# A change to a kernel

A Trainium2 kernel in raw Bass for eight cores. Each change is traced through the code before it is run; then its result is given, and at the end why.

## The inputs

From the reference program:

~~~python
kernel_name = 'mk_recurrent_d1_jaxref_1024_0d6967'
def setup_inputs(seed: int = 0):
    np.random.seed(seed)
    _w = jnp.asarray
    def _L0_attn_setup():
        import jax, jax.numpy as jnp
        import numpy as np
        import math
        D_MODEL = 1024
        N_HEADS = 16
        D_HEAD = D_MODEL // N_HEADS
        DECAY_MAX = 0.99
        LN_EPS = 1e-05
        def _decay_mask(S):
            i = jnp.arange(S, dtype=jnp.float32)[:, None]
            j = jnp.arange(S, dtype=jnp.float32)[None, :]
            diff = i - j
            return jnp.where(diff >= 0, jnp.power(jnp.float32(DECAY_MAX), diff), 0.0)
        key = jax.random.key(seed)
        ks = jax.random.split(key, 12)
        B, S = (2, 2048)
        x = jax.random.normal(ks[0], (B, S, D_MODEL), dtype=jnp.float32)
        def w(k):
            return jax.random.normal(k, (D_MODEL, D_MODEL), dtype=jnp.float32) * 0.02
        return {'x': x, 'Wq': w(ks[1]), 'bq': jnp.zeros((D_MODEL,), jnp.float32), 'Wk': w(ks[2]), 'bk': jnp.zeros((D_MODEL,), jnp.float32), 'Wv': w(ks[3]), 'bv': jnp.zeros((D_MODEL,), jnp.float32), 'Wg': w(ks[4]), 'bg': jnp.zeros((D_MODEL,), jnp.float32), 'Wo': w(ks[5]), 'bo': jnp.zeros((D_MODEL,), jnp.float32), 'gamma': jnp.ones((D_MODEL,), jnp.float32), 'beta': jnp.zeros((D_MODEL,), jnp.float32)}
    _L0_attn_in = _L0_attn_setup()
    def _L0_ffn_setup():
        import jax, jax.numpy as jnp
        import numpy as np
        N_EMBD = 1024
        N_STATE = 4096
        key = jax.random.key(seed)
        k_x, k_w1, k_b1, k_w2, k_b2 = jax.random.split(key, 5)
        x = jax.random.normal(k_x, (4, 2048, N_EMBD), dtype=jnp.float32)
        w1 = jax.random.normal(k_w1, (N_EMBD, N_STATE), dtype=jnp.float32) * (1.0 / np.sqrt(N_EMBD))
        b1 = jax.random.normal(k_b1, (N_STATE,), dtype=jnp.float32) * 0.02
        w2 = jax.random.normal(k_w2, (N_STATE, N_EMBD), dtype=jnp.float32) * (1.0 / np.sqrt(N_STATE))
        b2 = jax.random.normal(k_b2, (N_EMBD,), dtype=jnp.float32) * 0.02
        return {'x': x, 'w1': w1, 'b1': b1, 'w2': w2, 'b2': b2}
    _L0_ffn_in = _L0_ffn_setup()
    _d = {
        "L0_attn_x": _L0_attn_in["x"],
        "L0_attn_Wq": _L0_attn_in["Wq"],
        "L0_attn_bq": _L0_attn_in["bq"],
        "L0_attn_Wk": _L0_attn_in["Wk"],
        "L0_attn_bk": _L0_attn_in["bk"],
        "L0_attn_Wv": _L0_attn_in["Wv"],
        "L0_attn_bv": _L0_attn_in["bv"],
        "L0_attn_Wg": _L0_attn_in["Wg"],
        "L0_attn_bg": _L0_attn_in["bg"],
        "L0_attn_Wo": _L0_attn_in["Wo"],
        "L0_attn_bo": _L0_attn_in["bo"],
        "L0_attn_gamma": _L0_attn_in["gamma"],
        "L0_attn_beta": _L0_attn_in["beta"],
        "L0_ffn_w1": _L0_ffn_in["w1"],
        "L0_ffn_b1": _L0_ffn_in["b1"],
        "L0_ffn_w2": _L0_ffn_in["w2"],
        "L0_ffn_b2": _L0_ffn_in["b2"],
    }
    _x0 = _d["L0_attn_x"]
    _d["L0_attn_x"] = jax.random.normal(jax.random.fold_in(jax.random.key(seed), 1), (2, 8192, 1024), dtype=_x0.dtype)
    del _x0
    return _d
~~~

## The kernel

This version passes the check below. Parts that the changes do not touch are left out, as marked.

~~~python
import numpy as np
import ml_dtypes
from contextlib import ExitStack
import concourse.bass as bass
import concourse.mybir as mybir
from concourse.bass_utils import run_bass_kernel_spmd
F32 = mybir.dt.float32
BF16 = mybir.dt.bfloat16
I32 = mybir.dt.int32
AF = mybir.ActivationFunctionType
ALU = mybir.AluOpType
D = 0.99
SEG = 2048
PRE = 3072
CH = 128
NC = SEG // CH
NPT = PRE // 128
NPP = NPT // 2
TS = 10
NSL = 8
DM = 1024
NDM = DM // 128
NH, DH = 16, 64
NP = NH // 2
DFF = 4096
NDH = DFF // 128
EPS = 1e-5
MAGIC = 0x5f3759df
D128 = float(D ** 128)
NGF = 4
UN = [(q, 0, 512) for q in range(2 * NC - 1)] + [(2 * NC - 1, b0, w) for b0, w in
                                                 ((0, 256), (256, 128), (384, 128))]
UG = [0, 8, 16, 24, 34]
C_SQ, C_SUM, C_KD, C_EPS, C_BQ, C_BK, C_B1, C_MH, C_TRI, C_ID = 0, 26, 27, 28, 29, 37, 45, 77, 78, 206
C_IS = C_ID + 64
NCC = C_IS + NPT + 2
def build_nc():
    nc = bass.Bass("TRN2", target_bir_lowering=False, dynamic_dma_scratch_size=8192)
    xseg = nc.dram_tensor("xseg", [128, NC * DM], F32, kind="ExternalInput")
    cxp = nc.dram_tensor("cxp", [128, NCC + NPT * DM], F32, kind="ExternalInput")
    xpre = cxp[:, NCC:NCC + NPT * DM]
    Wq = nc.dram_tensor("Wq", [128, NDM * DM], F32, kind="ExternalInput")
    Wk = nc.dram_tensor("Wk", [128, NDM * DM], F32, kind="ExternalInput")
    Wv = nc.dram_tensor("Wv", [128, NDM * DM], F32, kind="ExternalInput")
    Wg = nc.dram_tensor("Wg", [128, NDM * DM], F32, kind="ExternalInput")
    Wo = nc.dram_tensor("Wo", [128, NDM * DM], F32, kind="ExternalInput")
    w1 = nc.dram_tensor("w1", [128, NDH * DM], F32, kind="ExternalInput")
    w2 = nc.dram_tensor("w2", [128, NDH * DM], F32, kind="ExternalInput")
    bkv = nc.dram_tensor("bkv", [128, 2 * DM], F32, kind="ExternalInput")
    bgb = nc.dram_tensor("bgb", [128, 3 * DM], F32, kind="ExternalInput")
    bob = nc.dram_tensor("bob", [128, DM], F32, kind="ExternalInput")
    b2b = nc.dram_tensor("b2b", [128, DM], F32, kind="ExternalInput")
    out = nc.dram_tensor("out", [SEG, DM], F32, kind="ExternalOutput")
    s_scr = nc.dram_tensor("s_scr", [SEG, DM], F32, kind="Internal")
    w1b = nc.dram_tensor("w1b", [128, 24 * DM], BF16, kind="Internal")
    w2b = nc.dram_tensor("w2b", [128, NDH * DM], BF16, kind="Internal")
    st = ExitStack()
    def SB(name, shape, dtype):
        return st.enter_context(nc.sbuf_tensor(name, shape, dtype))
    def PS(name, n):
        return st.enter_context(nc.psum_tensor(name, [128, n], F32))
    def SEM(name):
        return st.enter_context(nc.semaphore(name))
    WW = SB("WW", [128, 41056], BF16)
    W3 = WW[:, 0:24576]
    WGO = WW[:, 24576:40960]
    WXH = WW[:, 16384:16384 + 1028 * NPT].rearrange("p (j n) -> p j n", n=1028)
    W1A = SB("W1A", [128, 8192], BF16)
    xnT = SB("xnT", [128, 16384], BF16)
    AB = SB("AB", [128, 16384], BF16)
    CHB = SB("CHB", [128, 2 * NCC + 16384], BF16)
    cS = CHB[:, 0:2 * NCC].bitcast(F32)
    HB = CHB[:, 2 * NCC:2 * NCC + 16384]
    EB = SB("EB", [128, 5120], F32)
# ... lines 75 to 88 left out
    tri4 = cS[:, C_TRI:C_TRI + 128].unsqueeze(1).broadcast_to([128, 4, 128])
    def Wv_(dm, c0, n): return W3[:, 1024 * dm + c0:1024 * dm + c0 + n]
    def Wk_(dm, c0, n): return W3[:, 8192 + 1024 * dm + c0:8192 + 1024 * dm + c0 + n]
    def Wq_(dm, c0, n): return W3[:, 16384 + 1024 * dm + c0:16384 + 1024 * dm + c0 + n]
    def Wg_(dm, c0, n): return WGO[:, 1024 * dm + c0:1024 * dm + c0 + n]
    def Wo_(dm, c0, n): return WGO[:, 8192 + 1024 * dm + c0:8192 + 1024 * dm + c0 + n]
    def XH(j, c0, n):
        return WW[:, 16384 + 1028 * j + c0:16384 + 1028 * j + c0 + n]
    def MS(at, c0, n): return W1A[:, 1024 * at + c0:1024 * at + c0 + n]
    def w1_(k, dm):
        if k < 8:
            return W1A[:, 1024 * k + 128 * dm:1024 * k + 128 * dm + 128]
        return W3[:, 1024 * (k - 8) + 128 * dm:1024 * (k - 8) + 128 * dm + 128]
    def w2_(lt, c0, n):
        if lt < 16:
            return WGO[:, 1024 * lt + c0:1024 * lt + c0 + n]
        return AB[:, 1024 * (lt - 16) + c0:1024 * (lt - 16) + c0 + n]
    def xnT_(dm, t0, n):
        return xnT[:, 2048 * dm + t0:2048 * dm + t0 + n]
# ... lines 108 to 116 left out
    GG = AB[:, 14336:16384].bitcast(F32)
    xg = [HB[:, 4096:6144].bitcast(F32), HB[:, 6144:8192].bitcast(F32)]
    bkd = HB[:, 8192:9216]
    bvB = HB[:, 9216:10240]
    bgS = HB[:, 10240:12288].bitcast(F32)
    gmS = HB[:, 12288:14336].bitcast(F32)
    btS = HB[:, 14336:16384].bitcast(F32)
    tS = EB[:, 0:1024]
    sstg = [EB[:, 1024:2048], AB[:, 12288:14336].bitcast(F32)]
    As = EB[:, 2048:2560].bitcast(BF16)
    AsT = EB[:, 2560:3072].bitcast(BF16)
    AsT3 = AsT.rearrange("p (d n) -> p d n", n=128)
    S = EB[:, 3072:3584]
    S3 = S.rearrange("p (h n) -> p h n", n=64)
    Sbd = EB[:, 3584:4096].bitcast(BF16)
    Sbd3 = Sbd.rearrange("p (h n) -> p h n", n=128)
    boS = EB[:, 4096:5120]
    xpb = ([HB[:, 0:4096].bitcast(F32), HB[:, 4096:8192].bitcast(F32)]
           + [AB[:, 4096 * k:4096 * k + 4096].bitcast(F32) for k in range(4)]
           + [EB[:, 0:2048], EB[:, 2048:4096]]
           + [xnT[:, 4096 * k:4096 * k + 4096].bitcast(F32) for k in range(4)])
    TP = [AB[:, 10240 + 1024 * k:11264 + 1024 * k] for k in range(6)] + [
        EB[:, 0:512].bitcast(BF16), EB[:, 512:1024].bitcast(BF16)]
    zS = sstg[0]
    mB = As
    PX = AB[:, 0:1540].bitcast(F32)
    b2S = EB[:, 3072:4096]
    zF = [EB[:, 0:512], EB[:, 512:1024]]
    thF = [EB[:, 2048:2560], EB[:, 2560:3072]]
    sF = [EB[:, 4096:4608], EB[:, 4608:5120]]
    xF = [EB[:, 1024:1536], EB[:, 1536:2048]]
    ring = [PS("ring%d" % k, 512) for k in range(4)]
    psc = PS("psc", 1024)
    pR = PS("pR", 1024)
    ringb = [k[:, :].bitcast(BF16) for k in ring]
    bank = [ring[0][:, :], ring[1][:, :], ring[2][:, :], ring[3][:, :],
            psc[:, 0:512], psc[:, 512:1024], pR[:, 0:512], pR[:, 512:1024]]
    (U_K0, U_K1, U_TE, U_TO, U_G0, U_G1, U_V0, U_V1, U_Q0, U_Q1, U_KT, U_O0, U_O1) = range(13)
    def slot(i, u):
        return (13 * i + u) % 4
    def hslot(k):
        return (13 * NC + (k + 6 if k < 2 else k + 7 if k < 3 else k + 9 if k < 6
                           else k + 10 if k < 7 else k + 12)) % 4
    l_bkv, l_bg, l_bo = SEM("bkv_in"), SEM("bgb_in"), SEM("bo_in")
    l_b2 = SEM("b2_in")
    l_xt1 = [SEM("xpre_tile%d_in" % k) for k in range(NSL)]
    l_xp = [SEM("xpre_pair%d_in" % k) for k in range(NSL // 2, NPP)]
    l_xs = [SEM("xseg0_in"), SEM("xseg1_in")]
    l_wv, l_wk, l_wq, l_wg, l_wo = (SEM("wv_in"), SEM("wk_in"), SEM("wq_in"), SEM("wg_in"),
                                    SEM("wo_in"))
    l_w1a, l_w1c, l_w2c = SEM("w1a_in"), SEM("w1_cast"), SEM("w2_cast")
    l_w1r, l_w2g, l_w2o, l_w2h = SEM("w1r_in"), SEM("w2g_in"), SEM("w2o_in"), SEM("w2h_in")
    l_ss = [SEM("s0_stored"), SEM("s1_stored")]
    l_x = [SEM("x0_in"), SEM("x1_in")]
    l_s = [SEM("s0_in"), SEM("s1_in")]
    l_out = [SEM("out0_stored"), SEM("out1_stored")]
    p_x = SEM("m37_begun")
    p_m = SEM("m_summed")
    p_tr = SEM("m_transposed")
    p_z = SEM("z_summed")
    p_tp = SEM("tp_summed")
    p_s0 = SEM("s0_summed")
    p_k, p_v, p_q, p_g = SEM("k_summed"), SEM("v_summed"), SEM("q_summed"), SEM("g_summed")
    p_o = SEM("o_summed")
    p_sc, p_pv = SEM("scores_summed"), SEM("retained_summed")
    p_su = SEM("su_summed")
    p_kt, p_xt, p_at = SEM("k_transposed"), SEM("xn_transposed"), SEM("as_transposed")
    p_h, p_y = SEM("h_summed"), SEM("y_summed")
    d_ch = SEM("dve_chain")
    d_ve = SEM("variances")
    d_ln = SEM("xseg_stats")
    d_cb = SEM("cb_ready")
    d_pe = SEM("dve_prefix_evicted")
    d_zs, d_tp = SEM("z_ready"), SEM("tp_evicted")
    d_bk = SEM("bkd_ready")
    d_k, d_v, d_g = SEM("k_ready"), SEM("v_ready"), SEM("g_evicted")
    d_m = SEM("masked")
    d_su = SEM("state_ready")
    d_t, d_as = SEM("centred"), SEM("as_ready")
    d_z, d_u, d_w, d_o = SEM("z_evicted"), SEM("u_step"), SEM("w_step"), SEM("out_ready")
    a_xh = SEM("prefix_tiles")
    a_px = SEM("m37_kept")
    a_pe = SEM("act_prefix_evicted")
    a_xn, a_xt, a_at = SEM("xn_ready"), SEM("xnT_ready"), SEM("asT_ready")
    a_q, a_kt, a_sb, a_sig, a_o = (SEM("q_ready"), SEM("kt_ready"), SEM("sbd_ready"),
                                   SEM("sigmoid_ready"), SEM("o_evicted"))
    a_h, a_th = SEM("gelu_ready"), SEM("tanh_ready")
    g_nw = SEM("scale_step")
    g_xs = SEM("prefix_scales")
    g_ms, g_mb = SEM("zeroed"), SEM("mb_ready")
    g_gg, g_gb, g_s = SEM("gg_ready"), SEM("gb_ready"), SEM("s_ready")
    def sp_prog(e):
        e.dma_start(out=CHB[:, 0:2 * NCC + 2048].bitcast(F32), in_=cxp[:, 0:NCC + 1024]
                    ).then_inc(l_xt1[0], 16)
        for j in range(1, NSL):
            e.dma_start(out=xpb[j // 2][:, 1024 * (j % 2):1024 * (j % 2) + 1024],
                        in_=xpre[:, 1024 * j:1024 * j + 1024]).then_inc(l_xt1[j], 16)
        for pr in range(NSL // 2, NPP):
            e.dma_start(out=xpb[pr], in_=xpre[:, 2048 * pr:2048 * pr + 2048]
                        ).then_inc(l_xp[pr - NSL // 2], 16)
        def x_chunk(c):
            e.dma_start(out=xg[c % 2], in_=xseg[:, 1024 * c:1024 * c + 1024]
                        ).then_inc(l_xs[c % 2], 16)
        e.wait_ge(a_xh, 4)
        e.wait_ge(l_wv, 16)
        x_chunk(0)
        x_chunk(1)
        e.wait_ge(a_xn, 1)
        x_chunk(2)
        for i in range(NC + 2):
            if i + 3 < NC:
                e.wait_ge(a_xn, i + 2)
                x_chunk(i + 3)
            if i == NC - 1:
                e.wait_ge(p_q, 2 * NC)
                e.wait_ge(l_w1c, 16 * 6)
                e.dma_start(out=W3[:, :], in_=w1b[:, :]).then_inc(l_w1r, 16)
            if i == NC:
                e.wait_ge(p_g, 2 * NC)
                e.wait_ge(l_w2c, 16 * 8)
                e.dma_start(out=WGO[:, 0:8192], in_=w2b[:, 0:8192]).then_inc(l_w2g, 16)
            if i >= 2:
                o = i - 2
                e.wait_ge(g_s, o + 1)
                e.dma_start(out=s_scr[128 * o:128 * o + 128, :], in_=sstg[o % 2]).then_inc(l_ss[o % 2], 16)
        e.wait_ge(d_as, NC)
        e.wait_ge(p_pv, 4 * NC)
        e.wait_ge(l_ss[1], 8 * NC)
        e.dma_start(out=AB[:, :], in_=w2b[:, 16384:32768]).then_inc(l_w2h, 16)
        e.wait_ge(p_o, 2 * NC)
        e.dma_start(out=WGO[:, 8192:16384], in_=w2b[:, 8192:16384]).then_inc(l_w2o, 16)
        e.wait_ge(a_sb, 2 * NC)
        e.dma_start(out=b2S, in_=b2b[:, :]).then_inc(l_b2, 16)
        e.wait_ge(l_ss[0], 8 * NC)
        def again(q):
            n, c0 = q // 2, 512 * (q % 2)
            e.dma_start(out=xF[q % 2], in_=xseg[:, 1024 * n + c0:1024 * n + c0 + 512]
                        ).then_inc(l_x[q % 2], 16)
            e.dma_start(out=sF[q % 2], in_=s_scr[128 * n:128 * n + 128, c0:c0 + 512]
                        ).then_inc(l_s[q % 2], 16)
        again(0)
        again(1)
        for u, (q, b0, w) in enumerate(UN):
            n, c0 = q // 2, 512 * (q % 2) + b0
            e.wait_ge(d_o, u + 1)
            e.dma_start(out=out[128 * n:128 * n + 128, c0:c0 + w], in_=zF[q % 2][:, b0:b0 + w]
                        ).then_inc(l_out[q % 2], 16)
            if q + 2 < 2 * NC:
                again(q + 2)
        e.wait_ge(l_out[0], 16 * NC)
        e.wait_ge(l_out[1], 16 * (NC + 2))
    def pool_prog(e):
        e.wait_ge(l_xt1[0], 16)
        def scale(j):
            e.wait_ge(d_ve, j + 1)
            e.tensor_scalar(rs[:, j:j + 1], mvp[:, 2 * j + 1:2 * j + 2], EPS,
                            cS[:, C_IS + j:C_IS + j + 1], ALU.add, ALU.mult).then_inc(g_nw, 1)
            e.wait_ge(g_nw, 2 * j + 1)
            e.tensor_tensor(scA[:, j:j + 1], rs[:, j:j + 1], cS[:, C_MH:C_MH + 1],
                            ALU.pow).then_inc(g_nw, 1)
            e.wait_ge(g_nw, 2 * j + 2)
            e.tensor_scalar(biA[:, j:j + 1], mvp[:, 2 * j:2 * j + 1], -1.0, scA[:, j:j + 1],
                            ALU.mult, ALU.mult).then_inc(g_xs, 1)
        for j in range(NPT):
            scale(j)
            if j == NPT - 7:
                e.dma_start(out=W3[:, 0:8192], in_=Wv[:, :]).then_inc(l_wv, 16)
        e.dma_start(out=HB[:, 8192:10240], in_=bkv[:, :]).then_inc(l_bkv, 16)
        e.dma_start(out=W3[:, 8192:16384], in_=Wk[:, :]).then_inc(l_wk, 16)
        e.wait_ge(a_xh, 16)
        e.memset(Sbd, 0.0).then_inc(g_ms, 1)
        e.wait_ge(g_ms, 1)
        e.wait_ge(p_m, 8)
        e.wait_ge(d_pe, 6)
        e.wait_ge(a_pe, 4)
        e.tensor_copy(mB.rearrange("p (d n) -> p d n", n=128),
                      mcol[:, :].unsqueeze(2).broadcast_to([128, NDM, 128])).then_inc(g_mb, 1)
        e.dma_start(out=W3[:, 16384:24576], in_=Wq[:, :]).then_inc(l_wq, 16)
        e.dma_start(out=WGO[:, 0:8192], in_=Wg[:, :]).then_inc(l_wg, 16)
        e.dma_start(out=HB[:, 10240:16384].bitcast(F32), in_=bgb[:, :]).then_inc(l_bg, 16)
        e.dma_start(out=WGO[:, 8192:16384], in_=Wo[:, :]).then_inc(l_wo, 16)
        e.dma_start(out=boS, in_=bob[:, :]).then_inc(l_bo, 16)
        scale(NPT)
        scale(NPT + 1)
        e.wait_ge(p_tp, 8)
        e.dma_start(out=W1A[:, :], in_=w1[:, 0:8192]).then_inc(l_w1a, 16)
        e.wait_ge(l_bg, 16)
        e.wait_ge(g_ms, 1)
        for i in range(1, NC + 2):
            a, o = i - 1, i - 2
            if a < NC:
                e.wait_ge(a_sig, 2 * a + 2)
                if a >= 1:
                    e.wait_ge(d_t, a)
                    e.wait_ge(g_gb, a)
                if o >= 1:
                    e.wait_ge(g_s, o)
                e.tensor_tensor(GG, Gb, gmS, ALU.mult).then_inc(g_gg, 1)
                e.wait_ge(g_gg, a + 1)
                e.tensor_tensor(Gb, Gb, btS, ALU.mult).then_inc(g_gb, 1)
            if 1 <= i <= 6:
                k = i - 1
                e.dma_start(out=w1b[:, 4096 * k:4096 * k + 4096],
                            in_=w1[:, 8192 + 4096 * k:12288 + 4096 * k]).then_inc(l_w1c, 16)
            elif i <= 14:
                k = i - 7
                e.dma_start(out=w2b[:, 4096 * k:4096 * k + 4096],
# ... lines 324 to 326 left out
                e.wait_ge(g_gb, min(a + 1, NC))
                if o == 0:
                    e.wait_ge(l_bo, 16)
                e.tensor_tensor(sstg[o % 2], sstg[o % 2], boS, ALU.add).then_inc(g_s, 1)
    def dve_prog(v):
        nch = [0]
        def step(ins):
            nch[0] += 1
            ins.then_inc(d_ch, 1)
        def after_step():
            v.wait_ge(d_ch, nch[0])
        def bn(src, k):
            step(v.bn_stats(bnst[:, 12 * k:12 * k + 6], src[:, 0:512]))
            step(v.bn_stats(bnst[:, 12 * k + 6:12 * k + 12], src[:, 512:1024]))
            after_step()
            step(v.bn_aggr(mv[:, 2 * k:2 * k + 2], bnst[:, 12 * k:12 * k + 12]))
        def rsqrt(cs):
            after_step()
            step(v.tensor_scalar(nY.bitcast(I32)[:, cs], vE.bitcast(I32)[:, cs], 1, -1,
                                 ALU.logical_shift_right, ALU.bitwise_xor))
            after_step()
            step(v.tensor_scalar(nY.bitcast(I32)[:, cs], nY.bitcast(I32)[:, cs], MAGIC + 1,
                                 None, ALU.add))
            for _ in range(2):
                after_step()
                step(v.tensor_tensor(nT[:, cs], nY[:, cs], nY[:, cs], ALU.mult))
                after_step()
                step(v.scalar_tensor_tensor(nT[:, cs], nT[:, cs], -0.5, vE[:, cs],
                                            ALU.mult, ALU.mult))
                after_step()
                step(v.scalar_tensor_tensor(nY[:, cs], nT[:, cs], 1.5, nY[:, cs],
                                            ALU.add, ALU.mult))
            after_step()
        v.memset(zz[:, :], 0.0).then_inc(d_zz, 1)
        v.memset(warm[:, :], 1.0).then_inc(d_wm, 1)
        def stats(j):
            k = j % 4
            if j >= NPT:
                v.wait_ge(l_xs[j - NPT], 16)
                src = xg[j - NPT]
            else:
                if j < NSL:
                    v.wait_ge(l_xt1[j], 16)
                elif j % 2 == 0:
                    v.wait_ge(l_xp[(j - NSL) // 2], 16)
                src = xpb[j // 2][:, 1024 * (j % 2):1024 * (j % 2) + 1024]
            step(v.bn_stats(bnst[:, 12 * k:12 * k + 6], src[:, 0:512]))
            step(v.bn_stats(bnst[:, 12 * k + 6:12 * k + 12], src[:, 512:1024]))
            after_step()
            v.bn_aggr(mvp[:, 2 * j:2 * j + 2], bnst[:, 12 * k:12 * k + 12]).then_inc(d_ve, 1)
        for j in range(NPT):
            stats(j)
            if j == 0:
                v.wait_ge(l_xt1[0], 16)
                v.tensor_copy(WXH[:, :, 1024:1025], cS[:, C_SQ:C_SQ + NPT].unsqueeze(2)
                              ).then_inc(d_cb, 1)
        v.wait_ge(p_m, 1)
        v.tensor_copy(MS(0, 0, 512), bank[0]).then_inc(d_pe, 1)
        v.wait_ge(p_m, 2)
        v.tensor_copy(MS(1, 128, 448), bank[2][:, 0:448])
        v.tensor_copy(MS(4, 512, 64), bank[2][:, 448:512]).then_inc(d_pe, 1)
        v.wait_ge(p_m, 5)
        v.tensor_copy(MS(5, 640, 384), bank[6][:, 0:384])
        v.tensor_copy(mcol[:, 5:6], bank[6][:, 384:385])
        v.tensor_copy(MS(6, 768, 126), bank[6][:, 385:511]).then_inc(d_pe, 1)
        v.wait_ge(p_m, 6)
        v.tensor_copy(MS(2, 256, 380), bank[4][:, 0:380])
        v.tensor_copy(MS(6, 894, 130), bank[4][:, 380:510])
        v.tensor_copy(mcol[:, 6:7], bank[4][:, 510:511]).then_inc(d_pe, 1)
        v.wait_ge(p_m, 8)
        v.wait_ge(a_px, 2)
        v.tensor_tensor(MS(7, 896, 128), bank[1][:, 321:449], PX[:, 641:769], ALU.add)
        v.tensor_tensor(MS(3, 704, 320), bank[1][:, 0:320], PX[:, 320:640], ALU.add
                        ).then_inc(d_pe, 1)
        v.tensor_tensor(mcol[:, 3:4], bank[1][:, 320:321], PX[:, 640:641], ALU.add)
        v.tensor_tensor(mcol[:, 7:8], bank[1][:, 449:450], PX[:, 769:770], ALU.add)
        v.tensor_tensor(MS(3, 384, 320), bank[0][:, 0:320], PX[:, 0:320], ALU.add
# ... lines 404 to 439 left out
        psc3 = psc[:, :].rearrange("p (h n) -> p h n", n=128)
        def K(c):
            for ns in range(2):
                v.wait_ge(p_k, 2 * c + ns + 1)
                if c == 0:
                    v.wait_ge(d_bk, 1)
                if c >= 2:
                    v.wait_ge(p_su, 2 * (c - 1))
                v.scalar_tensor_tensor(Kt[c % 2][:, 512 * ns:512 * ns + 512],
                                       ring[slot(c, U_K0 + ns)][:, :], cS[:, C_KD:C_KD + 1],
                                       bkd[:, 512 * ns:512 * ns + 512], ALU.mult, ALU.add
                                       ).then_inc(d_k, 1)
        def V(c, ns):
            v.wait_ge(p_v, 2 * c + ns + 1)
            if c >= 2:
                v.wait_ge(p_su, 2 * (c - 1))
            v.tensor_tensor(Vb[c % 2][:, 512 * ns:512 * ns + 512], ring[slot(c, U_V0 + ns)][:, :],
                            bvB[:, 512 * ns:512 * ns + 512], ALU.add).then_inc(d_v, 1)
        def G(c, ns):
            if ns == 0 and c >= 1:
                v.wait_ge(d_as, c)
            v.wait_ge(p_g, 2 * c + ns + 1)
            if c == 0:
                v.wait_ge(l_bg, 16)
            v.tensor_tensor(Gb[:, 512 * ns:512 * ns + 512], ring[slot(c + 1, U_G0 + ns)][:, :],
                            bgS[:, 512 * ns:512 * ns + 512], ALU.add).then_inc(d_g, 1)
        def mask(a, b):
            v.wait_ge(p_sc, 4 * a + b + 1)
            if a >= 1:
                v.wait_ge(p_pv, 4 * (a - 1) + b + 1)
            v.tensor_tensor(Pb[b].rearrange("p (h n) -> p h n", n=128),
                            [psc, pR][b // 2][:, 512 * (b % 2):512 * (b % 2) + 512].rearrange(
                                "p (h n) -> p h n", n=128),
                            tri4, ALU.mult).then_inc(d_m, 1)
        def r_stats(a, ns):
            v.wait_ge(p_pv, 4 * a + 2 * ns + 2)
            step(v.bn_stats(bnst[:, 108 + 6 * ns:114 + 6 * ns], psc[:, 512 * ns:512 * ns + 512]))
        def x_stats(c):
            v.wait_ge(l_xs[c % 2], 16 * (c // 2 + 1))
            bn(xg[c % 2], 8)
            after_step()
            step(v.tensor_scalar(vE[:, 8:9], mv[:, 17:18], EPS, None, ALU.add))
        def x_scale(c):
            cs = slice(NPT + c, NPT + c + 1)
            step(v.tensor_copy(scA[:, cs], nY[:, 8:9]))
            v.scalar_tensor_tensor(biA[:, cs], mv[:, 16:17], -1.0, nY[:, 8:9],
                                   ALU.mult, ALU.mult).then_inc(d_ln, 1)
        def r_scale(k):
            after_step()
            step(v.bn_aggr(mv[:, 18:20], bnst[:, 108:120]))
            after_step()
            step(v.tensor_tensor(vE[:, 9:10], mv[:, 19:20], cS[:, C_EPS:C_EPS + 1], ALU.add))
            rsqrt(slice(k, 10))
        def state(a):
            for hh in range(2):
                r0 = 64 * hh
                v.wait_ge(p_su, 2 * a + 2)
                v.wait_ge(a_sb, 2 * a + 2)
                v.scalar_tensor_tensor(S3[r0:r0 + 64], S3[r0:r0 + 64], D128,
                                       pR3[r0:r0 + 64, :, r0:r0 + 64], ALU.mult, ALU.add
                                       ).then_inc(d_su, 1)
        def late(a):
            v.wait_ge(g_gg, a + 1)
            v.scalar_tensor_tensor(tS, psc[:, :], mv[:, 18:19], GG, ALU.subtract, ALU.mult
                                   ).then_inc(d_t, 1)
            v.wait_ge(d_t, a + 1)
            v.wait_ge(g_gb, a + 1)
            if a >= 1:
                v.wait_ge(p_at, a)
            v.scalar_tensor_tensor(As, tS, nY[:, 9:10], Gb, ALU.mult, ALU.add
                                   ).then_inc(d_as, 1)
        K(0)
        v.wait_ge(p_s0, 1)
        after_step()
        for hh in range(2):
            r0 = 64 * hh
            v.tensor_tensor(S3[r0:r0 + 64], S3[r0:r0 + 64], psc3[r0:r0 + 64, :, r0:r0 + 64],
                            ALU.add).then_inc(d_su, 1)
        V(0, 0)
        V(0, 1)
        x_stats(2)
        rsqrt(slice(8, 9))
        x_scale(2)
        for i in range(1, NC + 1):
            a = i - 1
            if i < NC:
                K(i)
            for b in range(4):
                mask(a, b)
            G(a, 0)
            G(a, 1)
            if i < NC:
                V(i, 0)
            r_stats(a, 0)
            r_stats(a, 1)
            if i < NC:
                V(i, 1)
                state(a)
            if i + 2 < NC:
                x_stats(i + 2)
                r_scale(8)
                x_scale(i + 2)
            else:
                r_scale(9)
            late(a)
        v.wait_ge(l_b2, 16)
        for u, (q, b0, w) in enumerate(UN):
            z, th, sq, xq = [k[q % 2][:, b0:b0 + w] for k in (zF, thF, sF, xF)]
            c0 = 512 * (q % 2) + b0
            v.wait_ge(p_y, u + 1)
            if q >= 2:
                v.wait_ge(l_out[q % 2], 16 * (q // 2))
            v.tensor_tensor(z, bank[4 + u % 4][:, 0:w], b2S[:, c0:c0 + w], ALU.add).then_inc(d_z, 1)
            v.wait_ge(d_z, u + 1)
            v.wait_ge(l_s[q % 2], 16 * (q // 2 + 1))
            v.scalar_tensor_tensor(sq, z, 0.5, sq, ALU.mult, ALU.mult).then_inc(d_w, 1)
            v.wait_ge(d_w, u + 1)
            v.wait_ge(a_th, u + 1)
            v.scalar_tensor_tensor(th, th, 1.0, sq, ALU.add, ALU.mult).then_inc(d_u, 1)
            v.wait_ge(d_u, u + 1)
            v.wait_ge(l_x[q % 2], 16 * (q // 2 + 1))
            v.tensor_tensor(z, th, xq, ALU.add).then_inc(d_o, 1)
    def act_prog(a):
        def xnorm(c):
            if c < 2:
                a.wait_ge(g_xs, NPT + 2)
            else:
                a.wait_ge(d_ln, c - 1)
            if c >= 1:
                a.wait_ge(p_xt, c)
            a.activation(xnb, xg[c % 2], AF.Identity, bias=biA[:, NPT + c:NPT + c + 1],
                         scale=scA[:, NPT + c:NPT + c + 1]).then_inc(a_xn, 1)
        def xT(c):
            a.wait_ge(p_xt, c + 1)
            a.copy(xnT3[:, :, 128 * c:128 * c + 128],
                   ringb[slot(0, U_TO) if c else 0].rearrange("p (d n) -> p d n", n=128)
                   ).then_inc(a_xt, 1)
        def Q(c, half):
            a.wait_ge(p_q, 2 * c + half + 1)
            if c >= 2:
                a.wait_ge(p_pv, 4 * (c - 1))
            for f in range(4 * half, 4 * half + 4):
                k = a.activation(Qb[c % 2][:, 128 * f:128 * f + 128],
                                 ring[slot(c, [U_Q0, U_Q1][half])]
                                 [:, 128 * (f % 4):128 * (f % 4) + 128],
                                 AF.Identity, bias=cS[:, C_BQ + f:C_BQ + f + 1])
            k.then_inc(a_q, 1)
        def KT(c):
            a.wait_ge(p_kt, c + 1)
            if c >= 1:
                a.wait_ge(p_sc, 4 * c)
            a.copy(KTb, ringb[slot(c, U_KT if c else U_TE)]).then_inc(a_kt, 1)
        def sbd(c):
            a.wait_ge(d_su, 2 * c + 2)
            if c == 0:
                a.wait_ge(g_ms, 1)
            else:
                a.wait_ge(p_pv, 4 * c)
            for hh in range(2):
                r0 = 64 * hh
                a.activation(Sbd3[r0:r0 + 64, :, r0:r0 + 64], S3[r0:r0 + 64], AF.Copy,
                             scale=D128).then_inc(a_sb, 1)
        def sig(c):
            for ns in range(2):
                a.wait_ge(d_g, 2 * c + ns + 1)
                g = Gb[:, 512 * ns:512 * ns + 512]
                a.activation(g, g, AF.Sigmoid).then_inc(a_sig, 1)
        def turned(i):
            halves = [ringb[slot(i, U_TE)], ringb[slot(i, U_TO)]]
            if i + 1 < NC:
                a.wait_ge(p_xt, i + 2)
            if i >= 2:
                a.wait_ge(p_at, i - 1)
                if i >= 3:
                    a.wait_ge(p_o, 2 * (i - 2))
                for h in range(2):
                    k = a.copy(AsT3[:, :, 64 * h:64 * h + 64],
                               halves[h][:, 0:512].rearrange("p (d n) -> p d n", n=64))
                k.then_inc(a_at, 1)
            if i + 1 < NC:
                for h in range(2):
                    t0 = 128 * (i + 1) + 64 * h
                    k = a.copy(xnT3[:, :, t0:t0 + 64],
                               halves[h][:, 512:1024].rearrange("p (d n) -> p d n", n=64))
                k.then_inc(a_xt, 1)
        def asT(o, k):
            a.wait_ge(p_at, o + 1)
            if o >= 1:
                a.wait_ge(p_o, 2 * o)
            a.copy(AsT, ringb[k]).then_inc(a_at, 1)
        def O(o, ns, k):
            a.wait_ge(p_o, 2 * o + ns + 1)
            if o >= 2 and ns == 0:
                a.wait_ge(l_ss[o % 2], 16 * (o // 2))
            a.copy(sstg[o % 2][:, 512 * ns:512 * ns + 512], ring[k][:, :]).then_inc(a_o, 1)
        def gelu(g, lt):
            k = 32 * g + lt
            a.wait_ge(p_h, k + 1)
            if lt == 0 and g >= 1:
                a.wait_ge(p_y, 8 * g)
            if k == 8:
                a.wait_ge(d_g, 2 * NC)
                a.wait_ge(g_gb, NC)
            a.activation(HB[:, 512 * lt:512 * lt + 512], ring[hslot(k)][:, :], AF.Gelu,
                         bias=cS[:, C_B1 + lt:C_B1 + lt + 1]).then_inc(a_h, 1)
        a.wait_ge(d_wm, 1)
        a.activation(warm[:, :], warm[:, :], AF.Sigmoid)
        for j in range(NPT):
            a.wait_ge(g_xs, j + 1)
            a.activation(XH(j, 0, 1024),
                         xpb[j // 2][:, 1024 * (j % 2):1024 * (j % 2) + 1024],
                         AF.Identity, bias=biA[:, j:j + 1], scale=scA[:, j:j + 1]
                         ).then_inc(a_xh, 1)
            if j == TS + 1:
                a.wait_ge(p_x, 1)
                a.copy(PX[:, 0:320], bank[0][:, 0:320]).then_inc(a_px, 1)
                a.copy(PX[:, 320:770], bank[1][:, 0:450]).then_inc(a_px, 1)
        a.wait_ge(p_m, 1)
        a.copy(MS(0, 512, 512), bank[1]).then_inc(a_pe, 1)
        a.wait_ge(p_m, 3)
        a.copy(mcol[:, 1:2], bank[3][:, 448:449])
        a.copy(mcol[:, 0:1], bank[3][:, 449:450])
        a.copy(MS(1, 576, 448), bank[3][:, 0:448]).then_inc(a_pe, 1)
        a.wait_ge(p_m, 4)
        a.copy(mcol[:, 4:5], bank[7][:, 448:449])
        a.copy(MS(4, 576, 448), bank[7][:, 0:448]).then_inc(a_pe, 1)
        a.wait_ge(p_m, 7)
        a.copy(mcol[:, 2:3], bank[5][:, 388:389])
        a.copy(MS(2, 636, 388), bank[5][:, 0:388]).then_inc(a_pe, 1)
        a.wait_ge(p_tr, 2)
        a.copy(MS3[:, 2:8, 128:256],
               bank[7].bitcast(BF16)[:, 0:768].rearrange("p (b n) -> p b n", n=128)
               ).then_inc(a_pe, 1)
        a.wait_ge(p_tr, 6)
        a.copy(MS(7, 768, 128), bank[3].bitcast(BF16)[:, 640:768])
        a.copy(MS3[:, 5:8, 512:640],
               bank[3].bitcast(BF16)[:, 0:384].rearrange("p (b n) -> p b n", n=128)
               ).then_inc(a_pe, 1)
        a.copy(MS3[:, 6:8, 640:768],
               bank[3].bitcast(BF16)[:, 384:640].rearrange("p (b n) -> p b n", n=128)
               ).then_inc(a_pe, 1)
        xnorm(0)
        xT(0)
        xnorm(1)
        KT(0)
        xT(1)
        Q(0, 0)
        Q(0, 1)
        sbd(0)
        xnorm(2)
        for i in range(1, NC):
            o = i - 2
            turned(i)
            sig(i - 1)
            Q(i, 0)
            Q(i, 1)
            KT(i)
            if o >= 0:
                O(o, 0, slot(i, U_O0))
                O(o, 1, slot(i, U_O1))
            sbd(i)
            if i + 2 < NC:
                xnorm(i + 2)
        sig(NC - 1)
        gelu(0, 0)
        gelu(0, 1)
        asT(NC - 2, slot(NC, 8))
        gelu(0, 2)
        O(NC - 2, 0, slot(NC, 10))
        O(NC - 2, 1, slot(NC, 11))
        gelu(0, 3)
        gelu(0, 4)
        gelu(0, 5)
        asT(NC - 1, slot(NC, 15))
        gelu(0, 6)
        O(NC - 1, 0, slot(NC, 17))
        O(NC - 1, 1, slot(NC, 18))
        gelu(0, 7)
        for lt in range(8, NDH):
            gelu(0, lt)
        for g in range(NGF):
            if g >= 1:
                for lt in range(NDH):
                    gelu(g, lt)
            for u in range(UG[g], UG[g + 1]):
                q, b0, w = UN[u]
                a.wait_ge(d_z, u + 1)
                if u >= 2:
# ... lines 728 to 730 left out
    def pe_prog(t):
        def mm(o, l, r, start, stop):
            return t.matmul(o, l, r, start=start, stop=stop, skip_group_check=True)
# ... lines 734 to 736 left out
        def row0(j, s0, s1):
            mm(bank[0], XH(j, 0, 128), XH(j, 0, 512), s0, s1)
            return mm(bank[1], XH(j, 0, 128), XH(j, 512, 512), s0, s1)
        def rows37(j, s0, s1):
            mm(bank[0][:, 0:320], XH(j, 384, 128), XH(j, 384, 320), s0, s1)
            mm(bank[1][:, 0:321], XH(j, 384, 128), XH(j, 704, 321), s0, s1)
            return mm(bank[1][:, 321:450], XH(j, 896, 128), XH(j, 896, 129), False, s1)
        t.wait_ge(d_cb, 1)
        for j in range(NPT):
            t.wait_ge(a_xh, j + 1)
            s0, s1 = j == 0, j == NPT - 1
            if j < TS:
                i = rows37(j, s0, j == TS - 1)
                if j == TS - 1:
                    i.then_inc(p_x, 1)
            elif j > TS + 1:
                k1 = row0(j, False, s1)
            mm(bank[2][:, 0:448], XH(j, 128, 128), XH(j, 128, 448), s0, s1)
# ... lines 755 to 762 left out
            k7 = mm(bank[5][:, 0:389], XH(j, 256, 128), XH(j, 636, 389), s0, s1)
            if j == TS + 1:
                t.wait_ge(a_px, 2)
                for jj in range(TS + 2):
                    row0(jj, jj == 0, False)
            if s1:
                for k in (k1, k2, k3, k4, k5, k6, k7):
                    k.then_inc(p_m, 1)
        def turn(at, bk, k0):
            for k, bt in enumerate(range(at + 1, NDM)):
                i = t.transpose(bank[bk].bitcast(BF16)[:, 128 * (k0 + k):128 * (k0 + k) + 128],
                                MS(at, 128 * bt, 128), ident)
            i.then_inc(p_tr, 1)
        t.wait_ge(d_pe, 1)
        t.wait_ge(a_pe, 1)
        for j in range(TS, NPT):
            i = rows37(j, j == TS, j == NPT - 1)
        i.then_inc(p_m, 1)
        t.wait_ge(d_pe, 4)
# ... lines 782 to 788 left out
        def z():
            t.wait_ge(g_mb, 1)
            for ns in range(2):
                for at in range(NDM):
                    i = mm(bank[ns], mB[:, 128 * at:128 * at + 128], Wv_(at, 512 * ns, 512),
                           at == 0, at == NDM - 1)
                i.then_inc(p_z, 1)
        def xT(c):
            t.wait_ge(a_xn, c + 1)
            if c == 0:
                t.wait_ge(d_zs, 2)
            k = ringb[slot(0, U_TO) if c else 0]
            for dm in range(NDM):
                i = t.transpose(k[:, 128 * dm:128 * dm + 128], xnb[:, 128 * dm:128 * dm + 128],
                                ident)
            i.then_inc(p_xt, 1)
        for n in range(NDM):
            at = 7 - n
            if n == 0:
                t.wait_ge(l_wv, 16)
            if n == 1:
                t.wait_ge(d_pe, 8)
                turn(3, 2, 0)
                t.wait_ge(a_pe, 7)
            if n >= 2:
                t.wait_ge(d_tp, n - 1)
            if n == 4:
                t.wait_ge(d_pe, 9)
            for bt in ((0, 1, 2, 4, 5, 6, 3, 7) if n == 0 else range(NDM)):
                if n == 0 and bt == 3:
                    t.wait_ge(d_pe, 5)
                for ns in range(2):
                    i = mm([psc, pR][n % 2][:, 512 * ns:512 * ns + 512],
                           MS(bt, 128 * at, 128), Wv_(bt, 512 * ns, 512),
                           bt == 0, bt == NDM - 1)
            i.then_inc(p_tp, 1)
            if n == 1:
                z()
            if n == 5:
                xT(0)
        def K(c):
            t.wait_ge(a_xt, c + 1)
            for ns in range(2):
                if c == 0:
                    t.wait_ge(l_wk, 16)
                elif ns == 0:
                    t.wait_ge(a_q, 2 * c)
                elif c == 1:
                    t.wait_ge(d_v, 1)
                else:
                    t.wait_ge(a_kt, c)
                for dm in range(NDM):
                    i = mm(ring[slot(c, U_K0 + ns)][:, :], xnT_(dm, 128 * c, 128),
                           Wk_(dm, 512 * ns, 512), dm == 0, dm == NDM - 1)
                i.then_inc(p_k, 1)
        def V(c, ns):
            if c == 0:
                t.wait_ge([a_kt, a_xt][ns], 1 + ns)
            else:
                if c + 1 < NC:
                    t.wait_ge(a_xt, c + 2)
                if c >= 2:
                    t.wait_ge(a_at, c - 1)
            for dm in range(NDM):
                i = mm(ring[slot(c, U_V0 + ns)][:, :], xnT_(dm, 128 * c, 128),
                       Wv_(dm, 512 * ns, 512), dm == 0, dm == NDM - 1)
            i.then_inc(p_v, 1)
        def Q(c, half):
            if c == 0:
                t.wait_ge(l_wq, 16)
                t.wait_ge(d_k, half + 1)
            else:
                t.wait_ge(d_g, 2 * c - 1 + half)
            for f in range(4 * half, 4 * half + 4):
                for dm in range(NDM):
                    i = mm(ring[slot(c, [U_Q0, U_Q1][half])]
                           [:, 128 * (f % 4):128 * (f % 4) + 128],
                           Wq_(dm, 128 * f, 128), xnT_(dm, 128 * c, 128), dm == 0, dm == NDM - 1)
            i.then_inc(p_q, 1)
        def G(c, ns):
            if c + 1 < NC:
                t.wait_ge(d_k, 2 * c + 3 + ns)
            for dm in range(NDM):
                i = mm(ring[slot(c + 1, U_G0 + ns)][:, :], xnT_(dm, 128 * c, 128),
                       Wg_(dm, 512 * ns, 512), dm == 0, dm == NDM - 1)
            i.then_inc(p_g, 1)
        def KT(c):
            t.wait_ge(d_k, 2 * c + 2)
            if c >= 1:
                t.wait_ge(d_v, 2 * c + 1)
            k = ringb[slot(c, U_KT if c else U_TE)]
            for hp in range(NP):
                i = t.transpose(k[:, 128 * hp:128 * hp + 128],
                                Kt[c % 2][:, 128 * hp:128 * hp + 128], ident)
            i.then_inc(p_kt, 1)
# ... lines 884 to 897 left out
        def retained(a):
            t.wait_ge(a_sb, 2 * a + 2)
            t.wait_ge(d_v, 2 * a + 2)
            for b in range(4):
                t.wait_ge(d_m, 4 * a + b + 1)
                if b % 2 == 0:
                    for hp in range(2 * b, 2 * b + 4):
                        mm(psc[:, 128 * hp:128 * hp + 128], Qb[a % 2][:, 128 * hp:128 * hp + 128],
                           Sbd[:, 128 * hp:128 * hp + 128], hp % 4 == 0, False)
                for k in range(4):
                    h = 8 * (b // 2) + 2 * k + b % 2
                    i = mm(psc[:, 64 * h:64 * h + 64], Pb[b][:, 128 * k:128 * k + 128],
                           Vb[a % 2][:, 64 * h:64 * h + 64], False, True)
                i.then_inc(p_pv, 1)
        def su(a):
            t.wait_ge(d_m, 4 * a + 4)
            for hp in range(NP):
                i = mm(pR[:, 128 * hp:128 * hp + 128], Kt[a % 2][:, 128 * hp:128 * hp + 128],
                       Vb[a % 2][:, 128 * hp:128 * hp + 128], True, True)
                if hp % 4 == 3:
                    i.then_inc(p_su, 1)
        def asT(o, k):
            t.wait_ge(d_as, o + 1)
            for dm in range(NDM):
                i = t.transpose(ringb[k][:, 128 * dm:128 * dm + 128],
                                As[:, 128 * dm:128 * dm + 128], ident)
            i.then_inc(p_at, 1)
# ... lines 925 to 937 left out
                    t.transpose(te[:, c1:c1 + 64], src[0:64, 128 * dm:128 * dm + 128],
                                ident[0:64, 0:64])
                    k = t.transpose(to[:, c1:c1 + 64], src[64:128, 128 * dm:128 * dm + 128],
                                    ident[64:128, 64:128])
                k.then_inc(done, 1)
        def O(o, ns, k):
            t.wait_ge(a_at, o + 1)
            if o == 0:
                t.wait_ge(l_wo, 16)
            for dm in range(NDM):
                i = mm(ring[k][:, :], AsT[:, 128 * dm:128 * dm + 128], Wo_(dm, 512 * ns, 512),
                       dm == 0, dm == NDM - 1)
            i.then_inc(p_o, 1)
        t.wait_ge(d_zs, 2)
        K(0)
        t.wait_ge(d_tp, 8)
        for hp in range(NP):
            for at in range(NDM):
                i = mm(psc[:, 128 * hp:128 * hp + 128], Wk_(at, 128 * hp, 128),
                       TP[at][:, 128 * hp:128 * hp + 128], at == 0, at == NDM - 1)
        i.then_inc(p_s0, 1)
        KT(0)
        xT(1)
        Q(0, 0)
        Q(0, 1)
        V(0, 0)
        V(0, 1)
        t.wait_ge(l_wg, 16)
        for i in range(1, NC):
            a, o = i - 1, i - 2
            K(i)
            scores(a)
            turns(i)
            G(a, 0)
            G(a, 1)
            V(i, 0)
            retained(a)
            su(a)
            V(i, 1)
            Q(i, 0)
            Q(i, 1)
            KT(i)
            if o >= 0:
                t.wait_ge(d_v, 2 * i + 2)
                O(o, 0, slot(i, U_O0))
                t.wait_ge(a_q, 2 * i + 1)
                O(o, 1, slot(i, U_O1))
        def H(g, lt):
            for dm in range(NDM):
                i = mm(ring[hslot(32 * g + lt)][:, :], w1_(lt, dm), xnT_(dm, 512 * g, 512),
                       dm == 0, dm == NDM - 1)
            i.then_inc(p_h, 1)
        a = NC - 1
        scores(a)
        t.wait_ge(a_q, 2 * NC)
        G(a, 0)
        t.wait_ge(a_kt, NC)
        G(a, 1)
        retained(a)
        t.wait_ge(l_w1a, 16)
        t.wait_ge(a_o, 2 * NC - 5)
        H(0, 0)
        t.wait_ge(a_o, 2 * NC - 4)
        H(0, 1)
        t.wait_ge(d_g, 2 * NC)
        asT(NC - 2, slot(NC, 8))
        H(0, 2)
        t.wait_ge(a_h, 1)
        O(NC - 2, 0, slot(NC, 10))
        t.wait_ge(a_h, 2)
        O(NC - 2, 1, slot(NC, 11))
        t.wait_ge(a_at, NC - 1)
        H(0, 3)
        t.wait_ge(a_h, 3)
        H(0, 4)
        t.wait_ge(a_o, 2 * NC - 3)
        H(0, 5)
        t.wait_ge(a_o, 2 * NC - 2)
        asT(NC - 1, slot(NC, 15))
        t.wait_ge(a_h, 4)
# ... lines 1018 to 1036 left out
        for g in range(NGF):
# ... lines 1038 to 1046 left out
            for u in range(UG[g], UG[g + 1]):
# ... lines 1048 to 1051 left out
                for lt in range(NDH):
                    if u == UG[g]:
                        t.wait_ge(a_h, 32 * g + lt + 1)
                    i = mm(bank[4 + u % 4][:, 0:w],
                           HB[:, 512 * lt + 128 * it:512 * lt + 128 * it + 128],
                           w2_(lt, c0, w), lt == 0, lt == NDH - 1)
                i.then_inc(p_y, 1)
# ... lines 1059 to 1066 left out
def _pm(a, nt, n):
    return np.ascontiguousarray(
        np.asarray(a, np.float32).reshape(nt, 128, n)
        .transpose(1, 0, 2).reshape(128, nt * n))
def _host_consts():
    j = np.arange(128, dtype=np.float64)
    kd = D ** (128 - j)
    tri = (np.arange(128)[None, :] >= np.arange(128)[:, None]).astype(np.float32)
    ident = np.eye(128, dtype=ml_dtypes.bfloat16).view(np.float32)
    return kd[:, None], EPS * 64.0 * kd[:, None] ** 2, tri, ident
def shared_inputs(inputs):
    f32 = np.float32
    def rows(*vs):
        v = np.concatenate([np.asarray(v, f32).reshape(-1) for v in vs])
        return np.ascontiguousarray(np.broadcast_to(v[None, :], (128, v.size)))
    w1 = np.asarray(inputs["L0_ffn_w1"], f32).reshape(NDM, 128, NDH, 128)
    return dict(
        Wq=_pm(inputs["L0_attn_Wq"], NDM, DM),
        Wk=_pm(inputs["L0_attn_Wk"], NDM, DM),
        Wv=_pm(inputs["L0_attn_Wv"], NDM, DM),
        Wg=_pm(inputs["L0_attn_Wg"], NDM, DM),
# ... lines 1088 to 1094 left out
def core_inputs(inputs, core, shared=None):
# ... lines 1096 to 1098 left out
    t0 = SEG * seg
    xseg = np.ascontiguousarray(x[b, t0:t0 + SEG], f32)
    xpre = np.zeros((PRE, DM), f32)
    lo = max(0, t0 - PRE)
# ... lines 1103 to 1108 left out
    def colT(v, nt):
        return np.asarray(v, f32).reshape(nt, 128).T
# ... lines 1111 to 1118 left out
    m = dict(shared if shared is not None else shared_inputs(inputs))
    m.update(xseg=_pm(xseg, NC, DM),
             cxp=np.ascontiguousarray(np.concatenate([cst, _pm(xpre, NPT, DM)], axis=1), dtype=f32))
    return m
def kernel(**inputs):
    shared = shared_inputs(inputs)
    in_maps = [core_inputs(inputs, core, shared) for core in range(8)]
    nc = build_nc()
    res = run_bass_kernel_spmd(nc, in_maps, core_ids=list(range(8)))
    shards = [res.results[i]["out"] for i in range(8)]
    full = np.concatenate(shards, axis=0).reshape(2, 8192, 1024)
    return np.ascontiguousarray(full.astype(np.float32))
if __name__ == "__main__":
# ... lines 1132 to 1134 left out
    }
    for nm in ["Wq", "Wk", "Wv", "Wg", "Wo"]:
        ins["L0_attn_" + nm] = (rng.standard_normal((1024, 1024)) * 0.02).astype(np.float32)
    for nm in ["bq", "bk", "bv", "bg", "bo", "gamma", "beta"]:
# ... lines 1139 to 1147 left out
~~~

## The check

Each version is built for the chip and then run in the instruction-level simulator with its race detector on. The run must end, and the outputs must be finite and agree with the reference within bounds. A version can fail by a data race, a semaphore race, a deadlock, NaN or inf, wrong values, a read of memory that it has not written, or a refusal by the build. The simulator fills memory that was never written with NaN and refuses most reads of bytes that still belong to an earlier tile.

## Change 1, to the kernel above

~~~diff
--- before.py
+++ after.py
@@ -16,7 +16,7 @@
 NC = SEG // CH
 NPT = PRE // 128
 NPP = NPT // 2
-TS = 10
+TS = 6
 NSL = 8
 DM = 1024
 NDM = DM // 128
@@ -162,6 +162,7 @@
     l_xt1 = [SEM("xpre_tile%d_in" % k) for k in range(NSL)]
     l_xp = [SEM("xpre_pair%d_in" % k) for k in range(NSL // 2, NPP)]
     l_xs = [SEM("xseg0_in"), SEM("xseg1_in")]
+    l_x01 = SEM("xseg_first_in")
     l_wv, l_wk, l_wq, l_wg, l_wo = (SEM("wv_in"), SEM("wk_in"), SEM("wq_in"), SEM("wg_in"),
                                     SEM("wo_in"))
     l_w1a, l_w1c, l_w2c = SEM("w1a_in"), SEM("w1_cast"), SEM("w2_cast")
@@ -219,8 +220,7 @@
                         ).then_inc(l_xs[c % 2], 16)
         e.wait_ge(a_xh, 4)
         e.wait_ge(l_wv, 16)
-        x_chunk(0)
-        x_chunk(1)
+        e.dma_start(out=HB[:, 4096:8192].bitcast(F32), in_=xseg[:, 0:2048]).then_inc(l_x01, 16)
         e.wait_ge(a_xn, 1)
         x_chunk(2)
         for i in range(NC + 2):
@@ -282,7 +282,9 @@
             if j == NPT - 7:
                 e.dma_start(out=W3[:, 0:8192], in_=Wv[:, :]).then_inc(l_wv, 16)
         e.dma_start(out=HB[:, 8192:10240], in_=bkv[:, :]).then_inc(l_bkv, 16)
-        e.dma_start(out=W3[:, 8192:16384], in_=Wk[:, :]).then_inc(l_wk, 16)
+        for h in range(2):
+            e.dma_start(out=W3[:, 8192 + 4096 * h:12288 + 4096 * h],
+                        in_=Wk[:, 4096 * h:4096 * h + 4096]).then_inc(l_wk, 16)
         e.wait_ge(a_xh, 16)
         e.memset(Sbd, 0.0).then_inc(g_ms, 1)
         e.wait_ge(g_ms, 1)
@@ -362,7 +364,7 @@
         def stats(j):
             k = j % 4
             if j >= NPT:
-                v.wait_ge(l_xs[j - NPT], 16)
+                v.wait_ge(l_x01, 16)
                 src = xg[j - NPT]
             else:
                 if j < NSL:
@@ -475,7 +477,7 @@
             v.wait_ge(p_pv, 4 * a + 2 * ns + 2)
             step(v.bn_stats(bnst[:, 108 + 6 * ns:114 + 6 * ns], psc[:, 512 * ns:512 * ns + 512]))
         def x_stats(c):
-            v.wait_ge(l_xs[c % 2], 16 * (c // 2 + 1))
+            v.wait_ge(l_xs[c % 2], 16 * (c // 2))
             bn(xg[c % 2], 8)
             after_step()
             step(v.tensor_scalar(vE[:, 8:9], mv[:, 17:18], EPS, None, ALU.add))
@@ -509,6 +511,9 @@
             v.scalar_tensor_tensor(As, tS, nY[:, 9:10], Gb, ALU.mult, ALU.add
                                    ).then_inc(d_as, 1)
         K(0)
+        x_stats(2)
+        rsqrt(slice(8, 9))
+        x_scale(2)
         v.wait_ge(p_s0, 1)
         after_step()
         for hh in range(2):
@@ -517,9 +522,6 @@
                             ALU.add).then_inc(d_su, 1)
         V(0, 0)
         V(0, 1)
-        x_stats(2)
-        rsqrt(slice(8, 9))
-        x_scale(2)
         for i in range(1, NC + 1):
             a = i - 1
             if i < NC:
@@ -528,19 +530,23 @@
                 mask(a, b)
             G(a, 0)
             G(a, 1)
+            if i + 2 < NC:
+                x_stats(i + 2)
             if i < NC:
                 V(i, 0)
             r_stats(a, 0)
             r_stats(a, 1)
-            if i < NC:
+            if 1 < i < NC:
                 V(i, 1)
-                state(a)
             if i + 2 < NC:
-                x_stats(i + 2)
                 r_scale(8)
                 x_scale(i + 2)
             else:
                 r_scale(9)
+            if i == 1:
+                V(i, 1)
+            if i < NC:
+                state(a)
             late(a)
         v.wait_ge(l_b2, 16)
         for u, (q, b0, w) in enumerate(UN):
@@ -685,8 +691,8 @@
         xT(1)
         Q(0, 0)
         Q(0, 1)
+        xnorm(2)
         sbd(0)
-        xnorm(2)
         for i in range(1, NC):
             o = i - 2
             turned(i)
@@ -830,7 +836,7 @@
             t.wait_ge(a_xt, c + 1)
             for ns in range(2):
                 if c == 0:
-                    t.wait_ge(l_wk, 16)
+                    t.wait_ge(l_wk, 32)
                 elif ns == 0:
                     t.wait_ge(a_q, 2 * c)
                 elif c == 1:
@@ -973,9 +979,12 @@
             V(i, 0)
             retained(a)
             su(a)
-            V(i, 1)
+            if i > 1:
+                V(i, 1)
             Q(i, 0)
             Q(i, 1)
+            if i == 1:
+                V(i, 1)
             KT(i)
             if o >= 0:
                 t.wait_ge(d_v, 2 * i + 2)
~~~

### Trace

1. The diff, in order.
 - `TS` 10 → 6: prefix loops on PE and ACT, banks 0 and 1, `PX`.
 - New semaphore `l_x01`; the two first `x_chunk` calls become one DMA into `HB[:, 4096:8192]`.
 - Wk load split into two DMAs on `l_wk`; `K(0)` waits 32.
 - DVE `stats(j >= NPT)` waits `l_x01`; `x_stats` waits `16 * (c // 2)` on `l_xs`.
 - DVE: `x_stats(2)`/`rsqrt`/`x_scale(2)` move ahead of the `p_s0` wait. In the loop `x_stats(i + 2)` moves up, `state` moves down, `V(1, 1)` moves later.
 - ACT: `xnorm(2)` moves ahead of `sbd(0)`.
 - PE: for i = 1, `V(1, 1)` moves after `Q(1, 1)`.

2. `TS = 6`, coverage. PE runs `rows37` for j = 0..5, with start at 0, and raises `p_x` at j = 5. At j = 7, `t.wait_ge(a_px, 2)` precedes `row0` for jj = 0..7; j = 8..23 continue through `j > TS + 1`. Afterwards `rows37` runs over `range(TS, NPT)`, 6..23, starting at 6. Row 0 therefore has all 24 tiles, and rows 3 and 7 are split 6 + 18 and added through `PX`. The third matmul of `rows37` has start False; the one before it with start True cleared bank 1's bits, so its first write overwrites, as the Trainium skill's PSUM page states.

3. `TS = 6`, storage and progress. Does `PX` hit a live tile? `PX` is `AB[:, 0:1540]`, inside `xpb[2]` = `AB[:, 0:4096]`, tiles 4 and 5. ACT copies after `XH(7)`, having read tiles 4 and 5 earlier; its wait on `p_x`, which PE raises after waiting `a_xh` 6, covers those reads. DVE's reads of them reach ACT through `d_ve` and `g_xs`. All twelve `xpb` entries are distinct, so no load returns there. ACT waits `p_x` after raising `a_xh` to 8; PE needs only 6 to raise `p_x`, so there is no cycle. Banks 0 and 1 are restarted only after `a_px` 2.

4. The joint load. `xseg[:, 0:2048]` gives 2048 floats; `HB[:, 4096:8192].bitcast(F32)` is 2048 floats, exactly `xg[0]` then `xg[1]`. It replaces `xpb[1]`, tiles 2 and 3, whose readers are done at `a_xh` 4. Both printed early readers in `stats` wait `l_x01` 16, which only this DMA raises.

5. The `l_xs` counts. Chunk 2 is now the first increment of `l_xs[0]`, chunk 3 the first of `l_xs[1]`. `x_stats(2)` waits 16, `x_stats(3)` 16, `x_stats(4)` 32, `x_stats(15)` 112: chunks 3, 5, …, 15 are seven loads, 112. Can chunk 4 help meet the wait for chunk 2? It is issued after `a_xn` 3, which needs `d_ln` 1, hence `x_stats(2)` complete. The counts are unambiguous.

6. Wk. h = 0 fills `W3[:, 8192:12288]`, h = 1 fills 12288:16384, from source 0:4096 and 4096:8192. The cast is issued from Pool, where the skill's DMA page permits it. The wait of 32 is the total of both increments, so neither partial state satisfies it. `K(0)` precedes every other printed PE use of Wk on that queue.

7. Early `x_stats(2)` on DVE. It follows `K(0)`, which needs `p_k`, hence `a_xt` 1 and `xnorm(0)`. SP then has `a_xn` 1 and issues chunk 2; nothing in that chain awaits `p_s0` or `d_su`. The following `after_step()` uses the larger `nch`, so any earlier step covering `S` is still covered. Within the block, `bn`, `vE`, `rsqrt` and `x_scale` are joined by `after_step`. ACT's `xnorm(2)` waits `d_ln` 1 and `p_xt` 2; PE's `xT(1)` precedes `Q(0, 0)`, so moving it before `sbd(0)` blocks nothing.

8. `x_scale`: ACT reads both `scA` and `biA` after `d_ln`, which hangs on the second instruction only. The `scA` copy is an earlier DVE instruction on a strict FIFO with the pipe flushed between; the moved block keeps these same two instructions adjacent.

9. Moved `x_stats(i + 2)` in the loop. Can it wait for something DVE has not produced? Trip i = 1: chunk 3 needs `a_xn` 2, done. Trip 2: chunk 4 needs `a_xn` 3, `xnorm(2)`, already released. Trip 4: chunk 6 needs `a_xn` 5, `xnorm(4)` at the end of ACT trip 2, which needs `state(1)` and `x_scale(4)` of DVE trip 2; SP also passes `g_s` 1, from output 0 in PE/ACT trip 2. Trip 13, the last, needs chunk 15, after `a_xn` 14, from ACT trip 11. Every dependence points at least one trip back.

10. Small-tile scratch. `x_stats` writes `bnst` 96:108, `mv` 16:18, `vE` 8; `r_stats` writes `bnst` 108:120; `r_scale` writes `mv` 18:20, `vE` 9. They are disjoint, and `r_scale` opens with `after_step`, covering the last `x_stats` step despite the V between. `late` of the previous trip read `mv` 18 and `nY` 9 before; its own wait on `d_t` covers the first read and the wait on `d_as` in `G(a, 0)` the second.

11. `state` after `x_scale`. It still waits `p_su` and `a_sb`, and still precedes `late(a)`. `r_scale` and `x_scale` need nothing from `d_su`. `sbd(i)` and later scores merely receive it later.

12. `V(1, 1)`. Slots for i = 1 are (1 + u) % 4: V0 3, V1 0, Q0 1, Q1 2, KT 3. Slot 0's former user is `U_TO`, evicted by `a_xt` 3, which `V(1, 0)` waited for. Q0 and Q1 wait `d_g` 1 and 2; `KT(1)` waits `d_k` 4 and `d_v` 3, the latter being `V(1, 0)` on slot 3. `p_v` and `d_v` both keep the order 3 then 4. `K(2)` takes slots 2 and 3, behind `a_q` 4 and `a_kt` 2.

13. Is the next user of slot 0, `turns(2)` with TE at (26 + 2) % 4 = 0, ordered behind DVE's `V(1, 1)`? The opening waits of `turns` and `scores` are left out. On DVE, `V(1, 1)` still comes before `state(0)` and `late(0)`, which must have read `pR` and `psc` before scores reuse them. So a wait there on `d_su` or `d_t` carries it, as would one on `d_v` 4. No printed line shows a gap.

14. Cycle check for i = 1: DVE reaches `V(1, 1)` after `r_stats`, needing `p_pv` 4; PE reaches it after `Q(1, 1)`, needing `d_g` 2, already given. `state(0)` needs `p_su` 2, raised before. It drains.

15. Weighing: no fault was found. The riskiest access is `V(1, 1)` in ring slot 0, closed on entry by `t.wait_ge(a_xt, c + 2)`; its exit rests partly on unprinted waits. The forecast is a pass.

Verdict before the run: it passes the check (chance of passing: 87 in 100).

### Result

The version passed the check. It also gave the right result on a Trainium2 chip.

## Why change 1 passed

A near version failed with a semaphore race:

~~~text
SemaphoreRace: PE (I-653) waits for semaphore $126 wk_in >= 16, which can be met by Pool (I-9974) (incremented it to 16) and also by Pool (I-9975) (incremented it to 32): on hardware the wait may pass after either.
~~~

From that version to this one:

~~~diff
--- before.py
+++ after.py
@@ -837,5 +837,5 @@
             for ns in range(2):
                 if c == 0:
-                    t.wait_ge(l_wk, 16)
+                    t.wait_ge(l_wk, 32)
                 elif ns == 0:
                     t.wait_ge(a_q, 2 * c)
~~~

A place that breaks easily is the split Wk load. One Wk DMA became two, and both end in `.then_inc(l_wk, 16)`, so the semaphore passes through 16 on its way to 32. PE's `K(0)` reads Wk through `Wk_(dm, 512 * ns, 512)` for `dm` 0 to 7, which spans both halves, `W3[:, 8192:12288]` and `W3[:, 12288:16384]`.

The line that keeps it right is `t.wait_ge(l_wk, 32)`. The two loads supply exactly 16 + 16, so 32 is reached only when both have posted in full.

The near version differs in that line alone, with 16. The message names the result: the PE wait "can be met by Pool (I-9974) (incremented it to 16) and also by Pool (I-9975) (incremented it to 32)". These are the two Wk loads, the only printed instructions that increment `l_wk`.

The checker's rule comes from the message. The Trainium skill's DMA page gives the chip side: two DMAs in flight on one semaphore can fill a count with each other's early engine completions, so a wait for 16 need not mean that either half has landed. No chip run of the near version is reported (not run). This version's chip run gave the right result.

The regrouped waits on `l_x01` and `l_xs` also match their increments: `x_stats(2)` waits 16 and `x_stats(15)` waits 112.

The trace in hindsight. The forecast was right. Step 6 decided it: "The wait of 32 is the total of both increments", the exact line on which the near version fails.

Step 3 is false in "so no load returns there": SP later loads `AB[:, :]` from `w2b`, which covers `PX`, but only after `d_as` reaches `NC`. Distinct `xpb` entries rule out only another prefix load.

Step 8 is false in "with the pipe flushed between": no wait stands between the `scA` copy and the `biA` write, and a Vector instruction whose operands start in the same quadrants as those before it may start before the earlier one has finished. What remains of the step is that the `scA` copy is an earlier DVE instruction on a strict FIFO, so ACT's wait on `d_ln`, which hangs on the second, covers both; that change 1 leaves these two instructions as they were; and that the detector reported no race on them.

The recounts of steps 2, 5 and 12 hold: 6 + 18 tiles, seven odd chunks giving 112, and slots 3, 0, 1, 2, 3.

Step 13 rested on left-out lines, the opening waits of `scores` and `turns`, and guessed which semaphore carries the order. The pass settles that the detector found no race on slot 0 there, not which wait closes it.

To carry over. When one DMA load is split into several that increment the same semaphore, check that each reader needing all the pieces waits for the sum of their increments, here 32, since a wait for 16 can be met by either.
